# A change to a kernel

A Trainium2 kernel in Tile for eight cores. Each change is traced through the code before it is run; then its result is given, and at the end why.

## The inputs

From the reference program:

~~~python
kernel_name = 'mk_prb_d1_jaxref_r8_1775c2'
~~~

The reference program's inputs, by name, type and shape, before any split over the cores:

~~~text
L0_attn_hidden_states: bfloat16 [8, 256, 128]
L0_attn_Wq: bfloat16 [128, 128]
L0_attn_Wf: bfloat16 [128, 128]
L0_attn_Wi: bfloat16 [128, 128]
L0_attn_g_weight: bfloat16 [128]
L0_attn_Wo: bfloat16 [128, 128]
L0_ffn_centroids: bfloat16 [8, 128]
L0_ffn_Wp: bfloat16 [128, 128]
L0_ffn_bp: bfloat16 [128]
L0_ffn_W1: bfloat16 [8, 128, 512]
L0_ffn_b1: bfloat16 [8, 512]
L0_ffn_W2: bfloat16 [8, 512, 128]
L0_ffn_b2: bfloat16 [8, 128]
~~~

## The kernel

This version passes the check below.

~~~python
import concourse.bass as bass
import concourse.tile as tile
from concourse import mybir
from concourse.libnrt import (
    PhysicalAddress,
    get_dma_mask_from_physical,
    logical_to_physical_core_id,
)
F32 = mybir.dt.float32
F16 = mybir.dt.float16
BF16 = mybir.dt.bfloat16
U32 = mybir.dt.uint32
ALU = mybir.AluOpType
ACT = mybir.ActivationFunctionType
ENG = mybir.EngineType
H = 8
DK = 16
D = 128
T = 256
E = 8
F = 512
PE_BIAS = (0, 1, 2, 3)
def input_shard_spec():
    return {"L0_attn_hidden_states": (("core_a", "core_b", "hbm"), None, None)}
def kernel(tc: tile.TileContext, ins: dict, outs: list) -> None:
    nc = tc.nc
    out = outs[0]
    x_d = ins["L0_attn_hidden_states"]
    V, S, P, PE, SP = nc.vector, nc.scalar, nc.gpsimd, nc.tensor, nc.sync
    with (
        tc.sbuf_pool(name="const", bufs=1) as cp,
        tc.sbuf_pool(name="work", bufs=1) as wp,
        tc.psum_pool(name="ph", bufs=2) as php,
        tc.psum_pool(name="py", bufs=2) as pyp,
        tc.psum_pool(name="pd", bufs=2) as pdp,
        tc.psum_pool(name="po", bufs=1) as pop,
        tc.psum_pool(name="pr", bufs=1) as prp,
        tc.manual_schedule(engines={ENG.PE, ENG.Activation, ENG.DVE, ENG.Pool, ENG.SP}),
    ):
        x = cp.tile([128, 2, D], BF16, name="x")
        wf = cp.tile([D, D], BF16, name="wf")
        wq = cp.tile([D, D], BF16, name="wq")
        wi = cp.tile([D, D], BF16, name="wi")
        wo = cp.tile([D, D], BF16, name="wo")
        wpj = cp.tile([D, D], BF16, name="wpj")
        gw = cp.tile([D, 1], BF16, name="gw")
        bp = cp.tile([D, 1], BF16, name="bp")
        cen = cp.tile([128, D], BF16, name="cen")
        b1r = cp.tile([128, F], BF16, name="b1r")
        b1c = cp.tile([128, E, 4], BF16, name="b1c")
        b2 = cp.tile([128, 2, D], BF16, name="b2")
        w1 = cp.tile([D, E, F], BF16, name="w1")
        w2 = cp.tile([128, E, 4, D], BF16, name="w2")
        land = cp.tile([128, 8, 2 * D], BF16, name="land")
        onesf = cp.tile([128, 128], F32, name="onesf")
        onesb = cp.tile([128, 1], BF16, name="onesb")
        identf = cp.tile([128, 128], F32, name="identf")
        identb = cp.tile([128, 128], BF16, name="identb")
        iden16 = cp.tile([128, 128], F16, name="iden16")
        bo = cp.tile([128, H], BF16, name="bo")
        bow = cp.tile([128, H, DK], BF16, name="bow")
        zb = cp.tile([128, 144], BF16, name="zb")
        pwn = cp.tile([128, 2], F32, name="pwn")
        pwh = cp.tile([128, 4], F32, name="pwh")
        epst = cp.tile([128, 1], F32, name="epst")
        iot = cp.tile([128, E], U32, name="iot")
        xT = cp.tile([D, T + 1], F16, name="xT")
        dx = cp.tile([D, T], F16, name="dx")
        wie = cp.tile([D, DK, H, DK], BF16, name="wie")
        dum = cp.tile([128, 512], BF16, name="dum")
        scr = cp.tile([128, 2], F32, name="scr")
        combp = wp.tile([128, 128], F32, name="combp")
        w1v = ins["L0_ffn_W1"].rearrange("e d f -> d e f")
        w2v = ins["L0_ffn_W2"].rearrange("e (p j) d -> p e j d", j=4)
        SP.dma_start(out=x[:], in_=x_d[0].rearrange("(p i) d -> p i d", i=2))
        S.dma_start(out=wf[:], in_=ins["L0_attn_Wf"][:, :])
        SP.dma_start(out=wi[:], in_=ins["L0_attn_Wi"][:, :])
        S.dma_start(out=wq[:], in_=ins["L0_attn_Wq"][:, :])
        V.memset(dum[:].bitcast(U32), 0)
        V.memset(epst[:], 1e-5)
        V.memset(cen[:].bitcast(U32), 0)
        V.memset(b1r[:].bitcast(U32), 0)
        V.memset(xT[:, 0:1], 0.0)
        V.memset(land[:].bitcast(F32), 0.0)
        V.memset(onesb[:], 1.0)
        SP.dma_start(out=cen[0:E, :], in_=ins["L0_ffn_centroids"][:, :])
        SP.dma_start(out=wpj[:], in_=ins["L0_ffn_Wp"][:, :])
        SP.dma_start(out=bp[:], in_=ins["L0_ffn_bp"][:].rearrange("(p o) -> p o", o=1))
        SP.dma_start(out=w1[:, 0:1], in_=w1v[:, 0:1])
        SP.dma_start(out=b1r[0:E, :], in_=ins["L0_ffn_b1"][:, :])
        SP.dma_start(out=w2[:, 0:1], in_=w2v[:, 0:1])
        SP.dma_start(out=w1[:, 1:3], in_=w1v[:, 1:3])
        SP.dma_start(out=w2[:, 1:3], in_=w2v[:, 1:3])
        SP.dma_start(out=w1[:, 3:5], in_=w1v[:, 3:5])
        SP.dma_start(out=b1c[:], in_=ins["L0_ffn_b1"].rearrange("e (p j) -> p e j", j=4))
        SP.dma_start(out=w2[:, 3:5], in_=w2v[:, 3:5])
        SP.dma_start(out=gw[:], in_=ins["L0_attn_g_weight"][:].rearrange("(p o) -> p o", o=1))
        SP.dma_start(out=w1[:, 5:8], in_=w1v[:, 5:8])
        SP.dma_start(out=wo[:], in_=ins["L0_attn_Wo"][:, :])
        SP.dma_start(out=w2[:, 5:8], in_=w2v[:, 5:8])
        P.memset(onesf[:], 1.0)
        P.affine_select(out=identf[:], in_=onesf[:], pattern=[[-1, 128]], compare_op=ALU.is_equal,
                        fill=0.0, base=0, channel_multiplier=1)
        P.tensor_copy(iden16[:], identf[:])
        P.tensor_copy(identb[:], identf[:])
        P.memset(pwn[:], -0.5)
        P.memset(pwh[:], 0.5)
        P.memset(zb[:], 0.0)
        P.memset(bo[:], 0.125)
        P.affine_select(out=bo[:], in_=bo[:], pattern=[[-DK, H]], compare_op=ALU.is_ge,
                        fill=0.0, base=0, channel_multiplier=1)
        P.affine_select(out=bo[:], in_=bo[:], pattern=[[DK, H]], compare_op=ALU.is_ge,
                        fill=0.0, base=DK - 1, channel_multiplier=-1)
        P.iota(iot[:], pattern=[[1, E]], base=0, channel_multiplier=0)
        P.memset(b2[:].bitcast(U32), 0)
        P.memset(combp[:], 0.0)
        for i in range(2):
            SP.dma_start(out=b2[8 * i : 8 * i + 8, i], in_=ins["L0_ffn_b2"][:, :])
        S.activation(scr[:, 0:1], epst[:], ACT.Sqrt)
        warm = php.tile([128, 512], F32, name="warm", tag="h")
        for _ in range(8):
            PE.matmul(warm[:], lhsT=dum[:, 0:128], rhs=dum[:], start=True, stop=True)
        cj = wp.tile([128, D], F16, name="cj")
        cs = wp.tile([128, 1], F32, name="cs")
        cm_ = wp.tile([128, 1], F32, name="cm_")
        ci = wp.tile([128, 1], F32, name="ci")
        csq = wp.tile([128, D], BF16, name="csq")
        S.activation(csq[:], cen[:], ACT.Square, accum_out=cs[:])
        P.tensor_scalar(cm_[:], cs[:], 1e-14, None, op0=ALU.max)
        P.tensor_tensor(ci[:], cm_[:], pwn[:, 0:1], op=ALU.pow)
        P.tensor_scalar(ci[:], ci[:], 0.95, 1.0, op0=ALU.mult, op1=ALU.min)
        wiv = wi[:].rearrange("d (h j) -> d j h", j=DK)
        def widen(c, eng):
            dst = wie[:, 4 * c : 4 * c + 4]
            src = wiv[:, 4 * c : 4 * c + 4].unsqueeze(3).to_broadcast([D, 4, H, DK])
            if eng is S:
                S.activation(dst, src, ACT.Copy)
            else:
                eng.tensor_copy(dst, src)
        widen(0, P)
        st = wp.tile([128, 2, 6], F32, name="st")
        mv = wp.tile([128, 2, 2], F32, name="mv")
        for i in range(2):
            V.bn_stats(out=st[:, i], in_=x[:, i])
        for i in range(2):
            V.bn_aggr(out=mv[:, i], in_=st[:, i])
        sd = wp.tile([128, 2], F32, name="sd")
        rstd = wp.tile([128, 2], F32, name="rstd")
        S.activation(sd[:], mv[:, :, 1], ACT.Sqrt, bias=epst[:])
        S.activation(scr[:, 1:2], epst[:], ACT.Gelu)
        V.reciprocal(rstd[:], sd[:])
        xn = wp.tile([128, 2, D], F16, name="xn")
        for i in range(2):
            V.tensor_scalar(xn[:, i], x[:, i], mv[:, i, 0:1], rstd[:, i : i + 1],
                            op0=ALU.subtract, op1=ALU.mult)
        xtp = pop.tile([D, 2, 128], F16, name="xtp", tag="o")
        for i in range(2):
            PE.transpose(xtp[:, i], xn[:, i], iden16[:])
        xTt = xT[:, 1 : T + 1]
        V.tensor_copy(xT[:, 1 : T + 1 : 2], xtp[:, 0])
        S.activation(xT[:, 2 : T + 1 : 2], xtp[:, 1], ACT.Copy)
        widen(1, S)
        fps = pdp.tile([128, T], F32, name="fps", tag="d")
        PE.matmul(fps[:], lhsT=wf[:], rhs=xTt, start=True, stop=True)
        V.tensor_tensor(dx[:], xT[:, 0:T], xTt, op=ALU.subtract)
        xp = pyp.tile([D, T], F32, name="xp", tag="y")
        PE.matmul(xp[:], lhsT=wpj[:], rhs=xTt, start=True, stop=True)
        qps = pyp.tile([128, T], F32, name="qps", tag="y")
        PE.matmul(qps[:], lhsT=wq[:], rhs=xTt, start=True, stop=True)
        tf = wp.tile([128, T], F32, name="tf")
        a = wp.tile([128, T], F32, name="a")
        tq = wp.tile([128, T], F32, name="tq")
        q = wp.tile([128, T], BF16, name="q")
        bpf = wp.tile([D, 1], F32, name="bpf")
        xps = wp.tile([D, T], F16, name="xps")
        xpq = wp.tile([D, T], BF16, name="xpq")
        V.tensor_copy(bpf[:], bp[:])
        S.activation(tf[:], fps[:], ACT.Tanh, scale=0.5)
        S.activation(xps[:], xp[:], ACT.Identity, bias=bpf[:])
        S.activation(xpq[:], xp[:], ACT.Square, bias=bpf[:])
        S.activation(tq[:], qps[:], ACT.Tanh, scale=0.5)
        V.tensor_scalar(a[:], tf[:], 0.5, 0.5, op0=ALU.mult, op1=ALU.add)
        P.tensor_scalar(cj[:], cen[:], ci[:], None, op0=ALU.mult)
        P.tensor_copy(zb[:, 15:143:DK], bo[:])
        P.tensor_copy(bow[:], bo[:].unsqueeze(2).to_broadcast([128, H, DK]))
        widen(2, P)
        widen(3, P)
        dtiles = {}
        def dpair(j2):
            dps = pdp.tile([128, 2, T], F32, name="dps", tag="d")
            for jj in range(2):
                PE.matmul(dps[:, jj], lhsT=wie[:, 2 * j2 + jj].rearrange("d h k -> d (h k)"), rhs=dx[:],
                          start=True, stop=True)
            dtiles[j2] = dps
        us = wp.tile([128, DK, T], BF16, name="us")
        qus = wp.tile([128, DK, T], BF16, name="qus")
        def scan(j):
            V.tensor_tensor_scan(us[:, j], dtiles[j // 2][:, j % 2], a[:], 0.0, op0=ALU.add, op1=ALU.mult)
        def qmul(j, eng, n=1):
            if n == 1:
                eng.tensor_tensor(qus[:, j], us[:, j], q[:], op=ALU.mult)
            else:
                eng.tensor_tensor(qus[:, j : j + n], us[:, j : j + n],
                                  q[:].unsqueeze(1).to_broadcast([128, n, T]), op=ALU.mult)
        hps_of = {}
        hs = wp.tile([128, 2 * E, 2, T], BF16, name="hs")
        def mm1(n):
            e, h2 = divmod(n, 2)
            hps = php.tile([128, 2, T], F32, name="hps", tag="h")
            for k in range(2):
                j = 2 * h2 + k
                if e in PE_BIAS:
                    PE.matmul(hps[:, k], lhsT=b1r[:, j::4], rhs=identb[:, e : e + 1].to_broadcast([128, T]),
                              start=True, stop=False)
                PE.matmul(hps[:, k], lhsT=w1[:, e, j::4], rhs=xTt, start=e not in PE_BIAS, stop=True)
            hps_of[n] = hps
        def gelu(n):
            e, h2 = divmod(n, 2)
            if e in PE_BIAS:
                S.activation(hs[:, n], hps_of[n][:], ACT.Gelu)
            else:
                for k in range(2):
                    S.activation(hs[:, n, k], hps_of[n][:, k], ACT.Gelu,
                                 bias=b1f[:, e, 2 * h2 + k : 2 * h2 + k + 1])
        yps = {}
        def mm2(n):
            e, h2 = divmod(n, 2)
            g = e // 2
            if n % 4 == 0:
                yps[g] = pyp.tile([128, 2, 2, D], F32, name="yps", tag="y")
            for i in range(2):
                for k in range(2):
                    PE.matmul(yps[g][:, e % 2, i], lhsT=hs[:, n, k, i::2], rhs=w2[:, e, 2 * h2 + k],
                              start=(n % 4 == 0 and i == 0 and k == 0),
                              stop=(n % 4 == 3 and i == 1 and k == 1), skip_group_check=True)
        def red(j):
            PE.matmul(ops[:], lhsT=zb[:, 15 - j : 143 - j], rhs=qus[:, j], start=False, stop=(j == DK - 1),
                      skip_group_check=True)
        yc = wp.tile([128, E // 2, 2, 2, D], BF16, name="yc")
        def combine(g, eng):
            if eng is S:
                for e2 in range(2):
                    for i in range(2):
                        S.activation(yc[:, g, e2, i], yps[g][:, e2, i], ACT.Copy,
                                     scale=comb[:, i, 2 * g + e2 : 2 * g + e2 + 1])
            else:
                eng.tensor_tensor(yc[:, g], yps[g][:],
                                  comb[:, :, 2 * g : 2 * g + 2].rearrange("p i e -> p e i").unsqueeze(3)
                                  .to_broadcast([128, 2, 2, D]), op=ALU.mult)
        def gather(g):
            for e2 in range(2):
                PE.matmul(rest_ps[:].rearrange("p i d -> p (i d)"), lhsT=identb[:],
                          rhs=yc[:, g, e2].rearrange("p i d -> p (i d)"), start=False,
                          stop=(g == 3 and e2 == 1), skip_group_check=True)
        rt = wp.tile([128, 2, 9], F32, name="rt")
        ss = wp.tile([128, 2], F32, name="ss")
        sm = wp.tile([128, 2], F32, name="sm")
        xn2 = wp.tile([128, 2], F32, name="xn2")
        omx = wp.tile([128, 2], F32, name="omx")
        cn2 = wp.tile([128, E], F32, name="cn2")
        omc = wp.tile([128, E], F32, name="omc")
        base = wp.tile([128, 2, E], F32, name="base")
        df = wp.tile([128, 2, E], F32, name="df")
        dn = wp.tile([128, 2, E], F32, name="dn")
        na = wp.tile([128, 2, E], F32, name="na")
        mx = wp.tile([128, 2, 8], F32, name="mx")
        mi = wp.tile([128, 2, 8], U32, name="mi")
        ar = wp.tile([128, 2, 2], F32, name="ar")
        zm = wp.tile([128, 2, 2], F32, name="zm")
        z = wp.tile([128, 2, 2], F32, name="z")
        rc = wp.tile([128, 2], F32, name="rc")
        tw = wp.tile([128, 2, 2], F32, name="tw")
        cm = wp.tile([128, 2, 2, E], F32, name="cm")
        comb = combp[:, 0:16].rearrange("p (i e) -> p i e", i=2)
        cT = wp.tile([D, E], F16, name="cT")
        b1f = wp.tile([128, E, 4], F32, name="b1f")
        gwf = wp.tile([D, 1], F32, name="gwf")
        wog = wp.tile([D, D], BF16, name="wog")
        qv = wp.tile([128, T], BF16, name="qv")
        dpair(0)
        mm1(0)
        ctp = prp.tile([D, 128], F16, name="ctp", tag="r")
        PE.transpose(ctp[:], cj[:], iden16[:])
        S.activation(cT[:], ctp[:, 0:E], ACT.Copy)
        rps = prp.tile([128, 3, 16], F32, name="rps", tag="r")
        PE.matmul(rps[:, 2, 0:8], lhsT=cs[:].to_broadcast([128, 128]), rhs=identf[:, 0:8], start=True, stop=True)
        for i in range(2):
            PE.matmul(rps[:, i, 0:1], lhsT=xpq[:, i::2], rhs=onesb[:], start=True, stop=True)
        for i in range(2):
            PE.matmul(rps[:, i, 1:9], lhsT=xps[:, i::2], rhs=cT[:], start=True, stop=True)
        scan(0)
        gelu(0)
        mm1(1)
        V.tensor_copy(rt[:], rps[:, 0:2, 0:9])
        V.tensor_scalar(cn2[:], rps[:, 2, 0:8], 0.9025, None, op0=ALU.min)
        P.tensor_scalar(ss[:], rt[:, :, 0], 1e-14, None, op0=ALU.max)
        P.tensor_tensor(sm[:], ss[:], pwn[:], op=ALU.pow)
        dpair(1)
        scan(1)
        gelu(1)
        V.scalar_tensor_tensor(q[:], in0=tq[:], scalar=1.0, in1=qps[:], op0=ALU.add, op1=ALU.mult)
        V.tensor_scalar(omc[:], cn2[:], -1.0, 1.0, op0=ALU.mult, op1=ALU.add)
        P.tensor_scalar(xn2[:], ss[:], 0.9025, None, op0=ALU.min)
        P.tensor_scalar(omx[:], xn2[:], -1.0, 1.0, op0=ALU.mult, op1=ALU.add)
        P.tensor_scalar(sm[:], sm[:], -1.9, -2.0, op0=ALU.mult, op1=ALU.max)
        for i in range(2):
            P.tensor_scalar(base[:, i], cn2[:], xn2[:, i : i + 1], None, op0=ALU.add)
        for i in range(2):
            P.tensor_scalar(dn[:, i], omc[:], omx[:, i : i + 1], 1e-7, op0=ALU.mult, op1=ALU.add)
        P.tensor_tensor(df[:], rt[:, :, 1:9], sm[:].unsqueeze(2).to_broadcast([128, 2, E]), op=ALU.mult)
        P.tensor_tensor(df[:], df[:], base[:], op=ALU.add)
        V.reciprocal(dn[:], dn[:])
        P.tensor_tensor(df[:], df[:], dn[:], op=ALU.mult)
        P.tensor_scalar(na[:], df[:], 5e-8, -2.0, op0=ALU.max, op1=ALU.mult)
        mm1(2)
        mm2(0)
        scan(2)
        gelu(2)
        vq = pop.tile([128, 2, T], F32, name="vq", tag="o")
        PE.matmul(vq[:, 0], lhsT=wi[:], rhs=xTt, start=True, stop=True)
        PE.matmul(vq[:, 1], lhsT=bow[:].rearrange("p h k -> p (h k)"), rhs=q[:], start=True, stop=True)
        vsb = wp.tile([128, T], F32, name="vsb")
        dpair(2)
        mm1(3)
        mm2(1)
        S.activation(vsb[:], vq[:, 0], ACT.Copy)
        scan(3)
        gelu(3)
        V.tensor_tensor(qv[:], vq[:, 1], vsb[:], op=ALU.mult)
        mm1(4)
        mm2(2)
        ops = pop.tile([128, T], F32, name="ops", tag="o")
        scan(4)
        gelu(4)
        rest_ps = prp.tile([128, 2, D], F32, name="rest_ps", tag="r")
        PE.matmul(rest_ps[:].rearrange("p i d -> p (i d)"), lhsT=identb[:], rhs=x[:].rearrange("p i d -> p (i d)"),
                  start=True, stop=False, skip_group_check=True)
        dpair(3)
        mm1(5)
        mm2(3)
        PE.matmul(ops[:], lhsT=identb[:], rhs=qv[:], start=True, stop=False, skip_group_check=True)
        scan(5)
        gelu(5)
        V.tensor_copy(b1f[:], b1c[:])
        mm1(6)
        mm2(4)
        scan(6)
        gelu(6)
        for i in range(2):
            V.max(out=mx[:, i], in_=na[:, i])
        mm1(7)
        dpair(4)
        mm2(5)
        scan(7)
        V.tensor_scalar(ar[:], mx[:, :, 0:2], -1.0, 1.0, op0=ALU.mult, op1=ALU.add)
        V.scalar_tensor_tensor(zm[:], in0=mx[:, :, 0:2], scalar=-2.0, in1=mx[:, :, 0:2], op0=ALU.add, op1=ALU.mult)
        for i in range(2):
            V.max_index(out=mi[:, i], in_max=mx[:, i], in_values=na[:, i])
        gelu(7)
        qmul(0, P)
        P.tensor_tensor(z[:], zm[:], pwh[:].rearrange("p (a b) -> p a b", a=2), op=ALU.pow)
        P.tensor_tensor(z[:], z[:], ar[:], op=ALU.add)
        scan(8)
        V.tensor_tensor(cm[:], iot[:].unsqueeze(1).unsqueeze(1).to_broadcast([128, 2, 2, E]),
                        mi[:, :, 0:2].unsqueeze(3).to_broadcast([128, 2, 2, E]), op=ALU.is_equal)
        V.reciprocal(rc[:], z[:, :, 1])
        V.tensor_tensor(rc[:], rc[:], z[:, :, 0], op=ALU.mult)
        V.tensor_scalar(tw[:, :, 0], rc[:], 1.0, None, op0=ALU.add)
        V.reciprocal(tw[:, :, 0], tw[:, :, 0])
        V.tensor_tensor(tw[:, :, 1], rc[:], tw[:, :, 0], op=ALU.mult)
        P.tensor_tensor(cm[:], cm[:], tw[:].unsqueeze(3).to_broadcast([128, 2, 2, E]), op=ALU.mult)
        P.tensor_tensor(comb, cm[:, :, 0], cm[:, :, 1], op=ALU.add)
        mm1(8)
        mm2(6)
        red(0)
        gelu(8)
        V.tensor_copy(gwf[:], gw[:])
        qmul(1, P)
        mm1(9)
        dpair(5)
        mm2(7)
        red(1)
        scan(9)
        gelu(9)
        qmul(2, P)
        S.activation(wog[:], wo[:], ACT.Copy, scale=gwf[:])
        mm1(10)
        scan(10)
        gelu(10)
        qmul(3, P)
        mm1(11)
        dpair(6)
        scan(11)
        gelu(11)
        qmul(4, P)
        mm1(12)
        red(2)
        scan(12)
        gelu(12)
        qmul(5, P)
        cbp = php.tile([128, 128], F32, name="cbp", tag="h")
        PE.transpose(cbp[:], combp[:], identf[:])
        cbT = wp.tile([128, 128], BF16, name="cbT")
        S.activation(cbT[:], cbp[:], ACT.Copy)
        combine(0, V)
        mm1(13)
        dpair(7)
        red(3)
        mm2(8)
        scan(13)
        gelu(13)
        qmul(6, P)
        for i in range(2):
            PE.matmul(rest_ps[:, i], lhsT=cbT[:], rhs=b2[:, i], start=False, stop=False, skip_group_check=True)
        combine(1, V)
        mm1(14)
        mm2(9)
        red(4)
        gather(0)
        scan(14)
        gelu(14)
        qmul(7, P)
        mm1(15)
        mm2(10)
        mm2(11)
        red(5)
        gather(1)
        scan(15)
        gelu(15)
        S.activation(scr[:, 0:1], epst[:], ACT.Sqrt)
        qmul(8, P)
        mm2(12)
        mm2(13)
        red(6)
        qmul(14, V, 2)
        qmul(9, P)
        combine(2, V)
        qmul(12, V, 2)
        mm2(14)
        mm2(15)
        red(7)
        red(8)
        qmul(10, V, 2)
        red(14)
        red(12)
        red(13)
        red(9)
        red(10)
        red(11)
        red(15)
        gather(2)
        osb = wp.tile([128, T], BF16, name="osb")
        osq = wp.tile([128, T], BF16, name="osq")
        V.tensor_copy(osb[:], ops[:])
        S.activation(osq[:], ops[:], ACT.Square)
        combine(3, V)
        gather(3)
        os2 = php.tile([128, 2], F32, name="os2", tag="h")
        for i in range(2):
            PE.matmul(os2[:, i : i + 1], lhsT=osq[:, i::2], rhs=onesb[:], start=True, stop=True)
        rs = wp.tile([128, 2], F32, name="rs")
        S.activation(rs[:], os2[:], ACT.Sqrt, scale=1.0 / D, bias=epst[:])
        aps = pdp.tile([128, 2, D], F32, name="aps", tag="d")
        for i in range(2):
            PE.matmul(aps[:, i], lhsT=osb[:, i::2], rhs=wog[:], start=True, stop=True)
        rest = wp.tile([128, 2, D], F32, name="rest")
        S.activation(rest[:], rest_ps[:], ACT.Copy)
        V.reciprocal(rs[:], rs[:])
        mine = wp.tile([128, 2, D], BF16, name="mine")
        for i in range(2):
            V.scalar_tensor_tensor(mine[:, i], in0=aps[:, i], scalar=rs[:, i : i + 1], in1=rest[:, i],
                                   op0=ALU.mult, op1=ALU.add)
        outv = out.rearrange("r (p i) d -> p r (i d)", i=2)
        mine_f = mine[:].rearrange("p i d -> p (i d)")
        SP.dma_start(out=outv[:, 0], in_=mine_f)
        with tc.collective(replica_groups=[list(range(8))], shared_outs=[land[:]], sems=1) as cc:
            for arm in tc.SwitchCoreId([mybir.EngineType.Pool]):
                rank = arm.logical % 8
                base = arm.logical - rank
                root = logical_to_physical_core_id(base, arm.node_id_4, trn_type="TRN2")
                phys = int(arm) % 128
                if rank == 0:
                    total = 0
                    for r in range(1, 8):
                        src = logical_to_physical_core_id(base + r, arm.node_id_4, trn_type="TRN2")
                        total += bin(get_dma_mask_from_physical(src, root)).count("1")
                    cc.wait_entry_barrier(synchronizes=[land[:]])
                    cc.wait_inc(cc.sems[0], total, acquire=[land[:]])
                else:
                    pa = PhysicalAddress.from_phys(root, node_id=arm.node_id_4)
                    cc.remote_dma(land[:, rank, :], mine_f, remote_sem=cc.sems[0], pid=pa.pnc,
                                  routing_id=pa.rid, dma_engine_mask=get_dma_mask_from_physical(phys, root))
        SP.dma_start(out=outv[:, 1:8], in_=land[:, 1:8])
~~~

## The check

Each version is built for the chip and then run in the instruction-level simulator with its race detector on. The run must end, and the outputs must be finite and agree with the reference within bounds. A version can fail by a data race, a semaphore race, a deadlock, NaN or inf, wrong values, a read of memory that it has not written, or a refusal by the build. The simulator fills memory that was never written with NaN and refuses most reads of bytes that still belong to an earlier tile. Tile gives a tile its slot at its first write; tiles of one tag take their slots in the order in which the code first writes them, while other ready work may be reordered; a deadlock over slots is found when the kernel is built.

## Change 1, to the kernel above

~~~diff
--- before.py
+++ after.py
@@ -32,9 +32,8 @@
         tc.sbuf_pool(name="work", bufs=1) as wp,
         tc.psum_pool(name="ph", bufs=2) as php,
         tc.psum_pool(name="py", bufs=2) as pyp,
-        tc.psum_pool(name="pd", bufs=2) as pdp,
+        tc.psum_pool(name="pd", bufs=3) as pdp,
         tc.psum_pool(name="po", bufs=1) as pop,
-        tc.psum_pool(name="pr", bufs=1) as prp,
         tc.manual_schedule(engines={ENG.PE, ENG.Activation, ENG.DVE, ENG.Pool, ENG.SP}),
     ):
         x = cp.tile([128, 2, D], BF16, name="x")
@@ -73,18 +72,18 @@
         w1v = ins["L0_ffn_W1"].rearrange("e d f -> d e f")
         w2v = ins["L0_ffn_W2"].rearrange("e (p j) d -> p e j d", j=4)
         SP.dma_start(out=x[:], in_=x_d[0].rearrange("(p i) d -> p i d", i=2))
+        V.memset(cen[:].bitcast(U32), 0)
+        S.dma_start(out=cen[0:E, :], in_=ins["L0_ffn_centroids"][:, :])
+        SP.dma_start(out=wi[:], in_=ins["L0_attn_Wi"][:, :])
         S.dma_start(out=wf[:], in_=ins["L0_attn_Wf"][:, :])
-        SP.dma_start(out=wi[:], in_=ins["L0_attn_Wi"][:, :])
-        S.dma_start(out=wq[:], in_=ins["L0_attn_Wq"][:, :])
         V.memset(dum[:].bitcast(U32), 0)
         V.memset(epst[:], 1e-5)
-        V.memset(cen[:].bitcast(U32), 0)
         V.memset(b1r[:].bitcast(U32), 0)
         V.memset(xT[:, 0:1], 0.0)
         V.memset(land[:].bitcast(F32), 0.0)
         V.memset(onesb[:], 1.0)
-        SP.dma_start(out=cen[0:E, :], in_=ins["L0_ffn_centroids"][:, :])
         SP.dma_start(out=wpj[:], in_=ins["L0_ffn_Wp"][:, :])
+        SP.dma_start(out=wq[:], in_=ins["L0_attn_Wq"][:, :])
         SP.dma_start(out=bp[:], in_=ins["L0_ffn_bp"][:].rearrange("(p o) -> p o", o=1))
         SP.dma_start(out=w1[:, 0:1], in_=w1v[:, 0:1])
         SP.dma_start(out=b1r[0:E, :], in_=ins["L0_ffn_b1"][:, :])
@@ -125,25 +124,29 @@
         cm_ = wp.tile([128, 1], F32, name="cm_")
         ci = wp.tile([128, 1], F32, name="ci")
         csq = wp.tile([128, D], BF16, name="csq")
-        S.activation(csq[:], cen[:], ACT.Square, accum_out=cs[:])
-        P.tensor_scalar(cm_[:], cs[:], 1e-14, None, op0=ALU.max)
-        P.tensor_tensor(ci[:], cm_[:], pwn[:, 0:1], op=ALU.pow)
-        P.tensor_scalar(ci[:], ci[:], 0.95, 1.0, op0=ALU.mult, op1=ALU.min)
         wiv = wi[:].rearrange("d (h j) -> d j h", j=DK)
         def widen(c, eng):
             dst = wie[:, 4 * c : 4 * c + 4]
             src = wiv[:, 4 * c : 4 * c + 4].unsqueeze(3).to_broadcast([D, 4, H, DK])
-            if eng is S:
-                S.activation(dst, src, ACT.Copy)
-            else:
-                eng.tensor_copy(dst, src)
-        widen(0, P)
+            eng.tensor_copy(dst, src)
         st = wp.tile([128, 2, 6], F32, name="st")
         mv = wp.tile([128, 2, 2], F32, name="mv")
         for i in range(2):
             V.bn_stats(out=st[:, i], in_=x[:, i])
         for i in range(2):
             V.bn_aggr(out=mv[:, i], in_=st[:, i])
+        V.scalar_tensor_tensor(csq[:], in0=cen[:], scalar=1.0, in1=cen[:], op0=ALU.mult, op1=ALU.mult,
+                               accum_out=cs[:])
+        P.tensor_scalar(cm_[:], cs[:], 1e-14, None, op0=ALU.max)
+        P.tensor_tensor(ci[:], cm_[:], pwn[:, 0:1], op=ALU.pow)
+        P.tensor_scalar(ci[:], ci[:], 0.95, 1.0, op0=ALU.mult, op1=ALU.min)
+        widen(0, P)
+        P.tensor_scalar(cj[:], cen[:], ci[:], None, op0=ALU.mult)
+        widen(1, P)
+        P.tensor_copy(zb[:, 15:143:DK], bo[:])
+        P.tensor_copy(bow[:], bo[:].unsqueeze(2).to_broadcast([128, H, DK]))
+        widen(2, P)
+        widen(3, P)
         sd = wp.tile([128, 2], F32, name="sd")
         rstd = wp.tile([128, 2], F32, name="rstd")
         S.activation(sd[:], mv[:, :, 1], ACT.Sqrt, bias=epst[:])
@@ -153,13 +156,12 @@
         for i in range(2):
             V.tensor_scalar(xn[:, i], x[:, i], mv[:, i, 0:1], rstd[:, i : i + 1],
                             op0=ALU.subtract, op1=ALU.mult)
-        xtp = pop.tile([D, 2, 128], F16, name="xtp", tag="o")
-        for i in range(2):
-            PE.transpose(xtp[:, i], xn[:, i], iden16[:])
+        xtp = [pop.tile([D, 128], F16, name="xtp0", tag="o"), pyp.tile([D, 128], F16, name="xtp1", tag="y")]
+        for i in range(2):
+            PE.transpose(xtp[i][:], xn[:, i], iden16[:])
         xTt = xT[:, 1 : T + 1]
-        V.tensor_copy(xT[:, 1 : T + 1 : 2], xtp[:, 0])
-        S.activation(xT[:, 2 : T + 1 : 2], xtp[:, 1], ACT.Copy)
-        widen(1, S)
+        V.tensor_copy(xT[:, 1 : T + 1 : 2], xtp[0][:])
+        S.activation(xT[:, 2 : T + 1 : 2], xtp[1][:], ACT.Copy)
         fps = pdp.tile([128, T], F32, name="fps", tag="d")
         PE.matmul(fps[:], lhsT=wf[:], rhs=xTt, start=True, stop=True)
         V.tensor_tensor(dx[:], xT[:, 0:T], xTt, op=ALU.subtract)
@@ -180,11 +182,6 @@
         S.activation(xpq[:], xp[:], ACT.Square, bias=bpf[:])
         S.activation(tq[:], qps[:], ACT.Tanh, scale=0.5)
         V.tensor_scalar(a[:], tf[:], 0.5, 0.5, op0=ALU.mult, op1=ALU.add)
-        P.tensor_scalar(cj[:], cen[:], ci[:], None, op0=ALU.mult)
-        P.tensor_copy(zb[:, 15:143:DK], bo[:])
-        P.tensor_copy(bow[:], bo[:].unsqueeze(2).to_broadcast([128, H, DK]))
-        widen(2, P)
-        widen(3, P)
         dtiles = {}
         def dpair(j2):
             dps = pdp.tile([128, 2, T], F32, name="dps", tag="d")
@@ -234,7 +231,7 @@
                               start=(n % 4 == 0 and i == 0 and k == 0),
                               stop=(n % 4 == 3 and i == 1 and k == 1), skip_group_check=True)
         def red(j):
-            PE.matmul(ops[:], lhsT=zb[:, 15 - j : 143 - j], rhs=qus[:, j], start=False, stop=(j == DK - 1),
+            PE.matmul(ops, lhsT=zb[:, 15 - j : 143 - j], rhs=qus[:, j], start=False, stop=(j == DK - 1),
                       skip_group_check=True)
         yc = wp.tile([128, E // 2, 2, 2, D], BF16, name="yc")
         def combine(g, eng):
@@ -249,7 +246,7 @@
                                   .to_broadcast([128, 2, 2, D]), op=ALU.mult)
         def gather(g):
             for e2 in range(2):
-                PE.matmul(rest_ps[:].rearrange("p i d -> p (i d)"), lhsT=identb[:],
+                PE.matmul(rest_ps, lhsT=identb[:],
                           rhs=yc[:, g, e2].rearrange("p i d -> p (i d)"), start=False,
                           stop=(g == 3 and e2 == 1), skip_group_check=True)
         rt = wp.tile([128, 2, 9], F32, name="rt")
@@ -279,43 +276,44 @@
         qv = wp.tile([128, T], BF16, name="qv")
         dpair(0)
         mm1(0)
-        ctp = prp.tile([D, 128], F16, name="ctp", tag="r")
+        ctp = pdp.tile([D, 128], F16, name="ctp", tag="d")
         PE.transpose(ctp[:], cj[:], iden16[:])
         S.activation(cT[:], ctp[:, 0:E], ACT.Copy)
-        rps = prp.tile([128, 3, 16], F32, name="rps", tag="r")
+        rps = pop.tile([128, 3, 16], F32, name="rps", tag="o")
         PE.matmul(rps[:, 2, 0:8], lhsT=cs[:].to_broadcast([128, 128]), rhs=identf[:, 0:8], start=True, stop=True)
+        mm1(1)
         for i in range(2):
             PE.matmul(rps[:, i, 0:1], lhsT=xpq[:, i::2], rhs=onesb[:], start=True, stop=True)
         for i in range(2):
             PE.matmul(rps[:, i, 1:9], lhsT=xps[:, i::2], rhs=cT[:], start=True, stop=True)
         scan(0)
         gelu(0)
-        mm1(1)
+        dpair(1)
         V.tensor_copy(rt[:], rps[:, 0:2, 0:9])
         V.tensor_scalar(cn2[:], rps[:, 2, 0:8], 0.9025, None, op0=ALU.min)
-        P.tensor_scalar(ss[:], rt[:, :, 0], 1e-14, None, op0=ALU.max)
+        V.tensor_scalar(ss[:], rt[:, :, 0], 1e-14, None, op0=ALU.max)
         P.tensor_tensor(sm[:], ss[:], pwn[:], op=ALU.pow)
-        dpair(1)
+        P.tensor_scalar(sm[:], sm[:], -1.9, -2.0, op0=ALU.mult, op1=ALU.max)
+        P.tensor_tensor(df[:], rt[:, :, 1:9], sm[:].unsqueeze(2).to_broadcast([128, 2, E]), op=ALU.mult)
         scan(1)
         gelu(1)
+        V.tensor_scalar(xn2[:], ss[:], 0.9025, None, op0=ALU.min)
+        V.tensor_scalar(omc[:], cn2[:], -1.0, 1.0, op0=ALU.mult, op1=ALU.add)
         V.scalar_tensor_tensor(q[:], in0=tq[:], scalar=1.0, in1=qps[:], op0=ALU.add, op1=ALU.mult)
-        V.tensor_scalar(omc[:], cn2[:], -1.0, 1.0, op0=ALU.mult, op1=ALU.add)
-        P.tensor_scalar(xn2[:], ss[:], 0.9025, None, op0=ALU.min)
-        P.tensor_scalar(omx[:], xn2[:], -1.0, 1.0, op0=ALU.mult, op1=ALU.add)
-        P.tensor_scalar(sm[:], sm[:], -1.9, -2.0, op0=ALU.mult, op1=ALU.max)
-        for i in range(2):
-            P.tensor_scalar(base[:, i], cn2[:], xn2[:, i : i + 1], None, op0=ALU.add)
-        for i in range(2):
-            P.tensor_scalar(dn[:, i], omc[:], omx[:, i : i + 1], 1e-7, op0=ALU.mult, op1=ALU.add)
-        P.tensor_tensor(df[:], rt[:, :, 1:9], sm[:].unsqueeze(2).to_broadcast([128, 2, E]), op=ALU.mult)
-        P.tensor_tensor(df[:], df[:], base[:], op=ALU.add)
-        V.reciprocal(dn[:], dn[:])
-        P.tensor_tensor(df[:], df[:], dn[:], op=ALU.mult)
-        P.tensor_scalar(na[:], df[:], 5e-8, -2.0, op0=ALU.max, op1=ALU.mult)
+        V.tensor_scalar(omx[:], xn2[:], -1.0, 1.0, op0=ALU.mult, op1=ALU.add)
+        V.tensor_tensor(base[:], xn2[:].unsqueeze(2).to_broadcast([128, 2, E]),
+                        cn2[:].unsqueeze(1).to_broadcast([128, 2, E]), op=ALU.add)
+        for i in range(2):
+            V.tensor_scalar(dn[:, i], omc[:], omx[:, i : i + 1], 1e-7, op0=ALU.mult, op1=ALU.add)
         mm1(2)
         mm2(0)
         scan(2)
         gelu(2)
+        V.reciprocal(dn[:], dn[:])
+        P.tensor_tensor(df[:], df[:], base[:], op=ALU.add)
+        P.tensor_tensor(df[:], df[:], dn[:], op=ALU.mult)
+        P.tensor_scalar(na[:], df[:], 5e-8, -2.0, op0=ALU.max, op1=ALU.mult)
+        qmul(0, P)
         vq = pop.tile([128, 2, T], F32, name="vq", tag="o")
         PE.matmul(vq[:, 0], lhsT=wi[:], rhs=xTt, start=True, stop=True)
         PE.matmul(vq[:, 1], lhsT=bow[:].rearrange("p h k -> p (h k)"), rhs=q[:], start=True, stop=True)
@@ -327,133 +325,129 @@
         scan(3)
         gelu(3)
         V.tensor_tensor(qv[:], vq[:, 1], vsb[:], op=ALU.mult)
+        for i in range(2):
+            V.max(out=mx[:, i], in_=na[:, i])
         mm1(4)
         mm2(2)
-        ops = pop.tile([128, T], F32, name="ops", tag="o")
+        acc = pop.tile([128, 2, T], F32, name="acc", tag="o")
+        ops = acc[:, 0]
+        rest_ps = acc[:, 1]
         scan(4)
+        V.tensor_scalar(ar[:], mx[:, :, 0:2], -1.0, 1.0, op0=ALU.mult, op1=ALU.add)
+        V.scalar_tensor_tensor(zm[:], in0=mx[:, :, 0:2], scalar=-2.0, in1=mx[:, :, 0:2], op0=ALU.add, op1=ALU.mult)
+        for i in range(2):
+            V.max_index(out=mi[:, i], in_max=mx[:, i], in_values=na[:, i])
+        P.tensor_tensor(z[:], zm[:], pwh[:].rearrange("p (a b) -> p a b", a=2), op=ALU.pow)
+        P.tensor_tensor(z[:], z[:], ar[:], op=ALU.add)
         gelu(4)
-        rest_ps = prp.tile([128, 2, D], F32, name="rest_ps", tag="r")
-        PE.matmul(rest_ps[:].rearrange("p i d -> p (i d)"), lhsT=identb[:], rhs=x[:].rearrange("p i d -> p (i d)"),
-                  start=True, stop=False, skip_group_check=True)
         dpair(3)
         mm1(5)
         mm2(3)
-        PE.matmul(ops[:], lhsT=identb[:], rhs=qv[:], start=True, stop=False, skip_group_check=True)
+        PE.matmul(ops, lhsT=identb[:], rhs=qv[:], start=True, stop=False, skip_group_check=True)
+        PE.matmul(rest_ps, lhsT=identb[:], rhs=x[:].rearrange("p i d -> p (i d)"),
+                  start=False, stop=False, skip_group_check=True)
         scan(5)
         gelu(5)
         V.tensor_copy(b1f[:], b1c[:])
+        V.tensor_tensor(cm[:], iot[:].unsqueeze(1).unsqueeze(1).to_broadcast([128, 2, 2, E]),
+                        mi[:, :, 0:2].unsqueeze(3).to_broadcast([128, 2, 2, E]), op=ALU.is_equal)
         mm1(6)
         mm2(4)
+        dpair(4)
         scan(6)
         gelu(6)
-        for i in range(2):
-            V.max(out=mx[:, i], in_=na[:, i])
+        V.tensor_copy(gwf[:], gw[:])
+        V.reciprocal(rc[:], z[:, :, 1])
+        V.tensor_tensor(rc[:], rc[:], z[:, :, 0], op=ALU.mult)
         mm1(7)
-        dpair(4)
         mm2(5)
         scan(7)
-        V.tensor_scalar(ar[:], mx[:, :, 0:2], -1.0, 1.0, op0=ALU.mult, op1=ALU.add)
-        V.scalar_tensor_tensor(zm[:], in0=mx[:, :, 0:2], scalar=-2.0, in1=mx[:, :, 0:2], op0=ALU.add, op1=ALU.mult)
-        for i in range(2):
-            V.max_index(out=mi[:, i], in_max=mx[:, i], in_values=na[:, i])
-        gelu(7)
-        qmul(0, P)
-        P.tensor_tensor(z[:], zm[:], pwh[:].rearrange("p (a b) -> p a b", a=2), op=ALU.pow)
-        P.tensor_tensor(z[:], z[:], ar[:], op=ALU.add)
-        scan(8)
-        V.tensor_tensor(cm[:], iot[:].unsqueeze(1).unsqueeze(1).to_broadcast([128, 2, 2, E]),
-                        mi[:, :, 0:2].unsqueeze(3).to_broadcast([128, 2, 2, E]), op=ALU.is_equal)
-        V.reciprocal(rc[:], z[:, :, 1])
-        V.tensor_tensor(rc[:], rc[:], z[:, :, 0], op=ALU.mult)
         V.tensor_scalar(tw[:, :, 0], rc[:], 1.0, None, op0=ALU.add)
         V.reciprocal(tw[:, :, 0], tw[:, :, 0])
-        V.tensor_tensor(tw[:, :, 1], rc[:], tw[:, :, 0], op=ALU.mult)
-        P.tensor_tensor(cm[:], cm[:], tw[:].unsqueeze(3).to_broadcast([128, 2, 2, E]), op=ALU.mult)
-        P.tensor_tensor(comb, cm[:, :, 0], cm[:, :, 1], op=ALU.add)
+        gelu(7)
+        dpair(5)
         mm1(8)
         mm2(6)
+        scan(8)
+        V.tensor_tensor(tw[:, :, 1], rc[:], tw[:, :, 0], op=ALU.mult)
+        V.tensor_tensor(cm[:], cm[:], tw[:].unsqueeze(3).to_broadcast([128, 2, 2, E]), op=ALU.mult)
+        V.tensor_tensor(comb, cm[:, :, 0], cm[:, :, 1], op=ALU.add)
+        gelu(8)
+        for j in range(1, 9):
+            qmul(j, P)
+        mm1(9)
+        mm2(7)
         red(0)
-        gelu(8)
-        V.tensor_copy(gwf[:], gw[:])
-        qmul(1, P)
-        mm1(9)
-        dpair(5)
-        mm2(7)
+        scan(9)
+        qmul(9, P)
+        combine(0, V)
+        gelu(9)
+        S.activation(wog[:], wo[:], ACT.Copy, scale=gwf[:])
+        dpair(6)
+        mm1(10)
         red(1)
-        scan(9)
-        gelu(9)
-        qmul(2, P)
-        S.activation(wog[:], wo[:], ACT.Copy, scale=gwf[:])
-        mm1(10)
         scan(10)
+        qmul(10, P)
         gelu(10)
-        qmul(3, P)
         mm1(11)
-        dpair(6)
-        scan(11)
-        gelu(11)
-        qmul(4, P)
-        mm1(12)
-        red(2)
-        scan(12)
-        gelu(12)
-        qmul(5, P)
         cbp = php.tile([128, 128], F32, name="cbp", tag="h")
         PE.transpose(cbp[:], combp[:], identf[:])
         cbT = wp.tile([128, 128], BF16, name="cbT")
+        mm2(8)
+        gather(0)
+        combine(1, V)
+        scan(11)
+        qmul(11, P)
+        gelu(11)
         S.activation(cbT[:], cbp[:], ACT.Copy)
-        combine(0, V)
+        dpair(7)
+        mm1(12)
+        mm2(9)
+        red(2)
+        red(3)
+        scan(12)
+        gelu(12)
+        for i in range(2):
+            PE.matmul(rest_ps[:, 128 * i : 128 * i + 128], lhsT=cbT[:], rhs=b2[:, i], start=False, stop=False,
+                      skip_group_check=True)
+        gather(1)
         mm1(13)
-        dpair(7)
-        red(3)
-        mm2(8)
+        mm2(10)
+        red(4)
+        red(5)
         scan(13)
         gelu(13)
-        qmul(6, P)
-        for i in range(2):
-            PE.matmul(rest_ps[:, i], lhsT=cbT[:], rhs=b2[:, i], start=False, stop=False, skip_group_check=True)
-        combine(1, V)
         mm1(14)
-        mm2(9)
-        red(4)
-        gather(0)
+        mm2(11)
+        red(6)
         scan(14)
+        qmul(12, V, 2)
         gelu(14)
-        qmul(7, P)
         mm1(15)
-        mm2(10)
-        mm2(11)
-        red(5)
-        gather(1)
+        mm2(12)
+        red(7)
+        red(8)
+        combine(2, V)
         scan(15)
         gelu(15)
         S.activation(scr[:, 0:1], epst[:], ACT.Sqrt)
-        qmul(8, P)
-        mm2(12)
         mm2(13)
-        red(6)
+        red(9)
+        mm2(14)
+        gather(2)
         qmul(14, V, 2)
-        qmul(9, P)
-        combine(2, V)
-        qmul(12, V, 2)
-        mm2(14)
-        mm2(15)
-        red(7)
-        red(8)
-        qmul(10, V, 2)
-        red(14)
+        red(10)
         red(12)
         red(13)
-        red(9)
-        red(10)
+        mm2(15)
+        combine(3, V)
         red(11)
+        red(14)
         red(15)
-        gather(2)
         osb = wp.tile([128, T], BF16, name="osb")
         osq = wp.tile([128, T], BF16, name="osq")
-        V.tensor_copy(osb[:], ops[:])
-        S.activation(osq[:], ops[:], ACT.Square)
-        combine(3, V)
+        V.tensor_copy(osb[:], ops)
+        S.activation(osq[:], ops, ACT.Square)
         gather(3)
         os2 = php.tile([128, 2], F32, name="os2", tag="h")
         for i in range(2):
@@ -464,7 +458,7 @@
         for i in range(2):
             PE.matmul(aps[:, i], lhsT=osb[:, i::2], rhs=wog[:], start=True, stop=True)
         rest = wp.tile([128, 2, D], F32, name="rest")
-        S.activation(rest[:], rest_ps[:], ACT.Copy)
+        S.activation(rest[:].rearrange("p i d -> p (i d)"), rest_ps, ACT.Copy)
         V.reciprocal(rs[:], rs[:])
         mine = wp.tile([128, 2, D], BF16, name="mine")
         for i in range(2):
~~~

### Trace

1. The diff, in order.
- Pools: `pd` goes to 3 bufs and `pr` is removed.
- DMA block: the `cen` memset moves to the front, its load goes to the S queue, and `wq` moves to SP.
- `csq`/`cs` move from S to `V.scalar_tensor_tensor(..., accum_out=cs[:])`. The `widen`, `cj`, `zb` and `bow` work is regrouped on P.
- `xtp` is split into `xtp0` (tag "o") and `xtp1` (tag "y").
- `ctp` goes to tag "d" and `rps` to tag "o".
- Routing arithmetic is split differently between P and V and issued earlier.
- `ops` and `rest_ps` become halves of one tile `acc` (tag "o"), with the first `rest_ps` matmul at `start=False`.
- The main loop is rescheduled: `dpair`, `mm2`, `red`, `qmul`, `combine`, `gather`, `cbp`.
- `rest` is written through a rearranged view.

2. PSUM space. Before: ph 2 + py 2 + pd 2 + po 1 + pr 1 = 8 banks. After: 2 + 2 + 3 + 1 = 8. `acc` is 2*256*4 = 2048 bytes, one bank; `rps` and the two `xtp` tiles are smaller. It fits.

3. Tag "o", one slot. First writes run `xtp0`, `rps`, `vq`, `acc`.
- `rps` waits for `V.tensor_copy(xT[:, 1 : T + 1 : 2], xtp[0][:])`, which needs only the transpose.
- `vq` waits for the readers of `rps`, namely `rt` and `cn2`. On V they follow `scan(0)`, which needs only `dpair(0)` and `a`. `q` for `vq[:, 1]` is also earlier on V, before `scan(2)`.
- `acc` waits for `qv` and `vsb`. Its first writer, `PE.matmul(ops, lhsT=identb[:], rhs=qv[:], start=True`, needs `qv` anyway.

No cycle is found on this tag.

4. Tag "y", two slots: `xtp1`, `xp`, `qps`, `yps0` to `yps3`.
- `qps` waits for the S copy of `xtp1`, which precedes it.
- `yps0` waits for `xps` and `xpq`; `yps1` (at `mm2(4)`) waits for `tq` and `q`.
- `yps2` at `mm2(8)` waits for `combine(0, V)`, placed after `scan(9)`. That combine needs `mm2(0..3)` and `comb`, both earlier.
- `yps3` at `mm2(12)` waits for `combine(1, V)`, before `scan(11)`. It needs `mm2(7)`, which precedes `red(0)` on PE.

Each release comes before the claim.

5. Tag "d", three slots: `fps`, `dps0`, `ctp`, `dps1` to `dps7`, `aps`.
- `dps1` takes the slot of `fps`, freed by `tf`.
- `dpair(4)` is issued before `scan(6)`: `dps2` and `dps3` may be live, while `dps1` ended at `scan(3)`. One slot is free.
- `dpair(5)` before `scan(8)` needs `dps2` gone after `scan(5)`.
- `dpair(6)` follows `scan(9)` and `dpair(7)` follows `scan(11)`.

No scan needs a pair placed behind it. This closes.

6. Tag "h", two slots. `mm1(1)` now precedes `gelu(0)`, but `warm` has no reader, so its slot is free. Late sequence: `h10`, `h11`, `cbp`, `h12`, `h13`.
- `cbp` needs `gelu(10)`, and `combp` from V after `scan(8)`.
- `h12` needs `gelu(11)`. `h13` needs `cbT`, which S issues right after `gelu(11)`.
- `h14` needs `gelu(12)`, `h15` needs `gelu(13)`, `os2` needs `gelu(14)`.

No wait points forward.

7. Does `rest_ps` start correctly with `start=False`? The order on PE is `ops` with `start=True`, then `rest_ps` with `start=False`. The PSUM page of the Trainium skill states that a `first_mm` matmul clears the written bits of the whole 2 KiB bank on the quadrants it writes, and that a later matmul without it overwrites where the bit is clear. `ops` sets bits on columns 0 to 255 only, so columns 256 to 511 are clear and `x` is written over whatever `vq` left. Later gathers and the `cbT` matmuls then add. No later `start=True` lands in `acc`: `red`, `gather` and the `b2` matmuls all say `start=False`. PE is listed in `manual_schedule`, and matmuls complete in program order. This closes; the two groups use disjoint columns, as the page requires.

8. Does sharing the bank make a collision? `osb` (V) and `osq` (S) read `ops` while `gather(3)` (PE) writes `rest_ps` in the same bank. The Trainium skill's PSUM page warns that such pairs collide even on different columns. Both halves belong to the one tile `acc`, and Tile serializes same-bank accesses by two engines within a tensor. `gather(3)` therefore waits for both reads, and neither read waits for `gather(3)`. The cost is time only. The split `xtp` tiles lie in separate banks.

9. Coverage.
- `qmul`: 0; 1 to 8 by the loop; 9, 10, 11 on P; 12-13 and 14-15 by `n=2` on V. All sixteen, each after its scan: the loop follows `scan(8)`, `qmul(12, V, 2)` follows `scan(14)`, `qmul(14, V, 2)` follows `scan(15)`.
- `red`: 0; 1; 2, 3; 4, 5; 6; 7, 8; 9; 10; 12, 13; 11; 14; 15. Sixteen, the stop last.
- `mm2` runs 0 to 15 in order, `gather` 0 to 3, `combine` 0 to 3.
- `rest_ps[:, 128 * i : 128 * i + 128]` matches the former `rest_ps[:, i]`.

10. Cross-engine waits for routing.
- P does `df` products, waits for `base` and `dn` from V (before and just after `scan(2)`), makes `na`, then `qmul(0, P)`.
- V reads `na` in `V.max` after `qv`; P needs nothing later than the `dn` reciprocal.
- P's `z` needs `zm` and `ar` after `scan(4)`; V reads `z` in `rc` after `scan(6)`.
- `combine(2, V)` before `scan(15)` needs `mm2(11)`, which sits behind `red(5)` and `gelu(11)`; `qmul(5, P)` needs no late scan.
- `gather(2)` follows `combine(2, V)`.

No loop. The arithmetic for `ss`, `xn2`, `omx`, `base`, `dn` and `sm` keeps its constants.

11. New operands.
- `csq` on V takes both inputs from `cen`, same quadrant, immediate scalar, `cs` in F32. The product is `cen*1*cen`. Is `accum_out` a sum along the row? The intended meaning is a sum, as for the S version; the printed lines do not define the reduction, so a small doubt stays.
- `cen` is cleared in full before the S load of rows 0 to 7, and Tile orders that overlap.
- `base` takes two broadcast SBUF views; no GpSimd operand is in PSUM: `ss` and `rt` are SBUF.
- `ops` and `rest_ps` are access patterns named before `red(0)` is called, of the same kind as `comb`.

12. Weighing. Slots, coverage, accumulation and waits all close. The riskiest new access is the `rest_ps` half of `acc`, closed by the preceding `PE.matmul(ops, ..., start=True` that clears the bank's bits. The remaining doubt is the V accumulator's reduction, which would show as wrong values. The forecast is a pass.

Verdict before the run: it passes the check (chance of passing: 83 in 100).

### Result

The version passed the check.

## Why change 1 passed

A near version read memory that it had not written, or went out of bounds:

~~~text
concourse.bass_interp.WorkerFailure: Worker process crashed during simulation: 1 (exit code 1), 2 (exit code 1), 3 (exit code 1), 4 (exit code 1), 5 (exit code 1), 6 (exit code 1), 7 (exit code 1), 8 (exit code 1)
Worker 1 raised RuntimeError: Attempt to read data for sbuf tensor us_254 (id: 56) accessed memory that's uninitialized
(The other workers' errors are in this exception's `raised`, and on stderr.)
~~~

From that version to this one:

~~~diff
--- before.py
+++ after.py
@@ -73,8 +73,8 @@
         w2v = ins["L0_ffn_W2"].rearrange("e (p j) d -> p e j d", j=4)
         SP.dma_start(out=x[:], in_=x_d[0].rearrange("(p i) d -> p i d", i=2))
+        V.memset(cen[:].bitcast(U32), 0)
         S.dma_start(out=cen[0:E, :], in_=ins["L0_ffn_centroids"][:, :])
         SP.dma_start(out=wi[:], in_=ins["L0_attn_Wi"][:, :])
         S.dma_start(out=wf[:], in_=ins["L0_attn_Wf"][:, :])
-        V.memset(cen[:].bitcast(U32), 0)
         V.memset(dum[:].bitcast(U32), 0)
         V.memset(epst[:], 1e-5)
@@ -374,5 +374,5 @@
         V.tensor_tensor(comb, cm[:, :, 0], cm[:, :, 1], op=ALU.add)
         gelu(8)
-        for j in range(1, 12):
+        for j in range(1, 9):
             qmul(j, P)
         mm1(9)
@@ -380,4 +380,5 @@
         red(0)
         scan(9)
+        qmul(9, P)
         combine(0, V)
         gelu(9)
@@ -387,4 +388,5 @@
         red(1)
         scan(10)
+        qmul(10, P)
         gelu(10)
         mm1(11)
@@ -396,4 +398,5 @@
         combine(1, V)
         scan(11)
+        qmul(11, P)
         gelu(11)
         S.activation(cbT[:], cbp[:], ACT.Copy)
~~~

The riskiest place is the run of products on the Pool queue. `qmul` reads `us[:, j]`, which only `scan(j)` writes, and Tile takes a read-after-write dependence from the writes already traced. A read traced ahead of its scan gets no wait for that scan; the later scan is instead ordered behind the read.

The near version had `for j in range(1, 12):` after `gelu(8)`, so j = 9, 10 and 11 were traced before `scan(9)`, `scan(10)` and `scan(11)`. The message says uninitialized memory of `us_254` was read. It names no instruction; the first such read is likely the product for j = 9.

Here `range(1, 9)` stops at j = 8, after `scan(8)`, and `qmul(9, P)`, `qmul(10, P)` and `qmul(11, P)` each directly follow their own scan. The remaining products, 12 to 15, run on V in pairs: `qmul(12, V, 2)` follows `scan(14)` and `qmul(14, V, 2)` follows `scan(15)`. The deciding rule comes from the code's trace order, and the message confirms the unwritten read. The diff also moves the `cen` memset ahead of its load: traced behind the load, as in the near version, it would have zeroed the centroids, a fault of values and not the unwritten read that the message reports.

The shared bank also holds: `ops` starts with `start=True`, clearing the bank's bits, and `rest_ps` then overwrites with `start=False`, as the Trainium skill's PSUM page states. A chip run is not run.

The trace in hindsight. The forecast was right. Step 9 decided it: it counted sixteen products, "each after its scan", and a recount agrees: one for j = 0, eight in the loop, three single ones for 9 to 11, and two pairs on V. It quoted positions only for the loop and the pairs, leaving the three single calls, which the diff adds, without a quoted order. The other line that differs, the `cen` memset, was checked in step 11, which rightly has it before the load. Step 11 left the V `accum_out` reduction open, which no printed line defines; the pass settles, for the simulator, that it gives values within the bounds.

To carry over. When multiplications are batched into a loop ahead of a software-pipelined producer, check for every index in the range that the line writing that slice is traced before the line reading it, because Tile derives no wait for a write that comes later.
